# A change to a kernel

A Trainium2 kernel in Tile for eight cores. Each change is traced through the code before it is run; then its result is given, and at the end why.

## The inputs

From the reference program:

~~~python
kernel_name = 'mk_xattn_ffn_d1_seqx_r4_ae4b90'
~~~

The reference program's inputs, by name, type and shape, before any split over the cores:

~~~text
x: bfloat16 [4, 512, 512]
ctx_512: bfloat16 [4, 512, 128]
L0_xattn_W0: bfloat16 [8, 128, 64]
L0_xattn_a_self0: bfloat16 [8, 64]
L0_xattn_a_neigh0: bfloat16 [8, 64]
L0_xattn_b0: bfloat16 [8, 64]
L0_xattn_W1: bfloat16 [8, 512, 64]
L0_xattn_a_self1: bfloat16 [8, 64]
L0_xattn_a_neigh1: bfloat16 [8, 64]
L0_xattn_b1: bfloat16 [8, 64]
L0_ffn_W1: bfloat16 [2048, 512]
L0_ffn_W2: bfloat16 [512, 2048]
~~~

## The kernel

This version passes the check below.

~~~python
from contextlib import ExitStack
from concourse import bass, mybir, masks
from concourse.libnrt import PhysicalAddress
from concourse.replica_groups import get_hbm_peer, logical_to_physical_core_id
from concourse.kernels.custom_comms.operand import get_peer_info
F32 = mybir.dt.float32
BF16 = mybir.dt.bfloat16
FP16 = mybir.dt.float16
U16 = mybir.dt.uint16
ALU = mybir.AluOpType
ACTF = mybir.ActivationFunctionType
AX = mybir.AxisListType
Pool = mybir.EngineType.Pool
H, FO, N, DFF = 8, 64, 512, 2048
MASK_VAL = -1.0e10
def input_shard_spec():
    return {
        "x": (("core_a", "core_b"), "hbm", None),
        "ctx_512": (("core_a", "core_b"), None, None),
        "L0_ffn_W1": (("core_a", "core_b", "hbm"), None),
        "L0_ffn_W2": (None, ("core_a", "core_b", "hbm")),
    }
def _rank_pa(arm, r):
    base = arm.logical - arm.logical % 8
    phys = logical_to_physical_core_id(base + r, arm.node_id_4)
    return PhysicalAddress.from_phys(phys, node_id=arm.node_id_4)
def kernel(tc, ins, outs):
    nc = tc.nc
    out = outs[0]
    x, ctx = ins["x"], ins["ctx_512"]
    W0, W1 = ins["L0_xattn_W0"], ins["L0_xattn_W1"]
    E = mybir.EngineType
    with ExitStack() as es:
        es.enter_context(tc.manual_schedule(engines={E.PE, E.Activation, E.DVE, E.Pool}))
        cst = es.enter_context(tc.sbuf_pool(name="cst", bufs=1))
        wk = es.enter_context(tc.sbuf_pool(name="wk", bufs=2))
        ps = es.enter_context(tc.psum_pool(name="ps", bufs=2))
        def misc(shape, dt, name, tag="misc"):
            return ps.tile(shape, dt, name=name, tag=tag, bufs=2 if tag in ("pt", "misc") else 1)
        xr = cst.tile([128, 2, 512], BF16, name="xr")
        cx = cst.tile([128, 4, 128], BF16, name="cx")
        w0 = cst.tile([128, H, FO], BF16, name="w0")
        w1 = cst.tile([128, 4, H, FO], BF16, name="w1")
        avec = [cst.tile([8, 128], BF16, name=f"avec{l}") for l in range(2)]
        brow = [cst.tile([1, 512], BF16, name=f"brow{l}") for l in range(2)]
        f1s = cst.tile([128, 2, 512], BF16, name="f1s")
        f2s = cst.tile([128, 4, 256], BF16, name="f2s")
        def load_a(eng, l, i):
            k = ("a_self", "a_neigh")[i] + str(l)
            eng.dma_start(out=avec[l][4 * i : 4 * i + 4, :], in_=ins["L0_xattn_" + k].rearrange("(k h) o -> k (h o)", k=4))
        def load_b(eng, l):
            eng.dma_start(out=brow[l][:], in_=ins[f"L0_xattn_b{l}"].rearrange("h o -> (h o)").unsqueeze(0))
        nc.sync.dma_start(out=w0[:], in_=W0.rearrange("h f o -> f h o"))
        load_a(nc.scalar, 0, 0)
        nc.sync.dma_start(out=cx[:], in_=ctx[0].rearrange("(t p) d -> p t d", p=128))
        load_a(nc.scalar, 0, 1)
        nc.sync.dma_start(out=xr[:], in_=x[0].rearrange("(t p) d -> p t d", p=128))
        for kt in range(4):
            nc.sync.dma_start(
                out=w1[:, kt], in_=W1[:, kt * 128 : (kt + 1) * 128, :].rearrange("h f o -> f h o")
            )
        load_b(nc.sync, 0)
        load_a(nc.sync, 1, 0)
        load_a(nc.sync, 1, 1)
        nc.sync.dma_start(out=f1s[:], in_=ins["L0_ffn_W1"].rearrange("(t p) d -> p t d", p=128))
        nc.sync.dma_start(out=f2s[:], in_=ins["L0_ffn_W2"].rearrange("(t p) f -> p t f", p=128))
        load_b(nc.sync, 1)
        sp_pid = nc.sync.partition_id()
        identf = cst.tile([128, 128], F32, name="identf")
        masks.make_identity(nc, identf[:])
        wz = cst.tile([128, 512], BF16, name="wz")
        nc.vector.memset(wz[:], 0.0)
        half = nc.vector.partition_id() & 1
        def warm(n, tag="misc"):
            w = misc([128, 512], F32, "warm", tag)
            for _ in range(n):
                nc.tensor.matmul(w[:], lhsT=wz[:, 0:128], rhs=wz[:], start=True, stop=True)
        warm(8)
        identb = cst.tile([128, 128], BF16, name="identb")
        nc.vector.tensor_copy(out=identb[:], in_=identf[:])
        nidentb = cst.tile([128, 128], BF16, name="nidentb")
        nc.vector.tensor_scalar_mul(out=nidentb[:], in0=identf[:], scalar1=-1.0)
        idq = identf[:].rearrange("p (q r) -> p r q", q=4)
        rowm = cst.tile([128, 4], F32, name="rowm")
        nc.vector.tensor_reduce(out=rowm[:], in_=idq[:, 0:4, :], axis=AX.X, op=ALU.add)
        mcN = cst.tile([128, 2], F32, name="mcN")
        nc.vector.tensor_add(out=mcN[:, 0:1], in0=rowm[:, 1:2], in1=rowm[:, 3:4])
        nc.vector.tensor_add(out=mcN[:, 1:2], in0=rowm[:, 0:1], in1=rowm[:, 2:3])
        nrowm = cst.tile([128, 4], F32, name="nrowm")
        nc.vector.tensor_scalar_mul(out=nrowm[:], in0=rowm[:], scalar1=-1.0)
        hmask = cst.tile([128, 4, H], F32, name="hmask")
        nc.gpsimd.memset(hmask[:], 0.0)
        for kb in range(4):
            for lo in (0, 64):
                h = 2 * kb + lo // 64
                nc.gpsimd.memset(hmask[lo : lo + 64, kb, h : h + 1], 1.0)
        phalf = cst.tile([128, 1], F32, name="phalf")
        nc.gpsimd.memset(phalf[:], 0.5)
        mhalf = cst.tile([128, 2], F32, name="mhalf")
        nc.gpsimd.memset(mhalf[:], -0.5)
        was = []
        for l in range(2):
            wa_ = cst.tile([128, (1, 4)[l], 4, 32], BF16, name=f"wa{l}")
            nc.gpsimd.memset(wa_[:], 0.0)
            was.append(wa_)
        onesrow = cst.tile([1, 128], BF16, name="onesrow")
        nc.gpsimd.memset(onesrow[:], 1.0)
        feats_ = []
        for l in range(2):
            ft = cst.tile([128, 4, H, FO + 1], BF16, name=f"feat{l}")
            nc.gpsimd.memset(ft[:, :, :, FO : FO + 1], 1.0)
            feats_.append(ft)
        onesf = cst.tile([128, 128], F32, name="onesf")
        nc.gpsimd.memset(onesf[:], 1.0)
        mone = cst.tile([128, 1], F32, name="mone")
        nc.gpsimd.memset(mone[:], -1.0)
        nmagic = cst.tile([128, 1], F32, name="nmagic")
        nc.gpsimd.memset(nmagic[:], -192.0)
        magic = cst.tile([128, 1], F32, name="magic")
        nc.gpsimd.memset(magic[:], 1536.0)
        identh = cst.tile([128, 128], FP16, name="identh")
        nc.gpsimd.tensor_copy(out=identh[:], in_=identf[:])
        psum_my = cst.tile([128, 2], F32, name="psum_my")
        psum_all = cst.tile([128, 8, 2], F32, name="psum_all")
        q1my = cst.tile([128, 4 * 256], BF16, name="q1my")
        q2my = cst.tile([128, 2 * 512], BF16, name="q2my")
        q1 = cst.tile([128, 8, 4 * 256], BF16, name="q1")
        q2 = cst.tile([128, 8, 2 * 512], BF16, name="q2")
        hT = [cst.tile([128, 4, 128], BF16, name=f"hT{t}") for t in range(4)]
        obuf = [cst.tile([128, 512], BF16, name=f"obuf{t}") for t in range(2)]
        gbuf = [cst.tile([128, 8, 512], BF16, name=f"gbuf{t}") for t in range(2)]
        cc = es.enter_context(
            tc.collective(
                replica_groups=[list(range(8))],
                shared_outs=[psum_all[:], q1[:], q2[:], hT[2][:], hT[3][:], gbuf[0][:], gbuf[1][:]],
                sems=8,
            )
        )
        s_sum, s_q1, s_q2, s_h0, s_h1, s_g0, s_g1, s_g2 = cc.sems
        st = wk.tile([128, 2, 6], F32, name="st")
        mv = cst.tile([128, 2, 2], F32, name="mv")
        ve = cst.tile([128, 2], F32, name="ve")
        rs = cst.tile([128, 2], F32, name="rs")
        nB = cst.tile([128, 2, 512], F32, name="nB")
        adj = cst.tile([128, 2, 512], F32, name="adj")
        def ln_stats(t):
            nc.vector.bn_stats(out=st[:, t, :], in_=xr[:, t, :])
        def ln_rs():
            for t in range(2):
                nc.vector.bn_aggr(out=mv[:, t, :], in_=st[:, t, :])
            nc.vector.tensor_scalar_add(out=ve[:], in0=mv[:, :, 1], scalar1=1e-5)
            nc.gpsimd.tensor_tensor(out=rs[:], in0=ve[:], in1=mhalf[:], op=ALU.pow)
        def mask_term(t):
            for hf in range(2):
                src = (half * 256) if hf == 0 else (256 - half * 256)
                nc.vector.tensor_scalar(
                    out=adj[:, t, hf * 256 : hf * 256 + 256], in0=xr[:, t, bass.ds(src, 256)],
                    scalar1=mv[:, t, 0:1], scalar2=rs[:, t : t + 1], op0=ALU.subtract, op1=ALU.mult,
                )
            nc.vector.tensor_scalar(
                out=nB[:, t, :], in0=adj[:, t, :], scalar1=1.0, scalar2=MASK_VAL,
                op0=ALU.subtract, op1=ALU.mult,
            )
        def amat_t(l):
            pa_ = misc([128, 8], BF16, "pa_", "av")
            nc.tensor.transpose(pa_[:], avec[l][:], identb[0:8, 0:8])
            return pa_
        def amat(l, pa_):
            acol = cst.tile([128, 8], F32, name=f"acol{l}")
            nc.vector.tensor_copy(out=acol[:], in_=pa_[:])
            a = cst.tile([128, 4, 2, H], BF16, name=f"amat{l}")
            for sn in range(2):
                nc.vector.scalar_tensor_tensor(
                    out=a[:, :, sn, :], in0=acol[:, 4 * sn : 4 * sn + 4].unsqueeze(2).to_broadcast([128, 4, H]),
                    scalar=(-1.0, 1.0)[sn], in1=hmask[:], op0=ALU.mult, op1=ALU.mult,
                )
            return a
        def fold_t(wblks, tag):
            pw = misc([128, len(wblks), 4, 128], BF16, "pw", tag)
            for i, w in enumerate(wblks):
                for b in range(4):
                    nc.tensor.transpose(pw[:, i, b, :], w[:, b * 128 : (b + 1) * 128], identb[:])
            return pw
        def fold_e(pw, n):
            wT = wk.tile([128, n, 4, 128], BF16, name="wT", tag=f"wT{n}")
            nc.scalar.copy(out=wT[:], in_=pw[:])
            return wT
        def fold_m(wT, n, a, tag):
            pf = misc([128, n, 2, H], F32, "pf", tag)
            for k in range(n):
                for kb in range(4):
                    nc.tensor.matmul(
                        pf[:, k].rearrange("p s h -> p (s h)"), lhsT=wT[:, k, kb, :],
                        rhs=a[:, kb].rearrange("p s h -> p (s h)"), start=(kb == 0), stop=(kb == 3),
                    )
            return pf
        def fold_w(l, k0, n, pf):
            for k in range(n):
                nc.vector.tensor_copy(
                    out=was[l][:, k0 + k, :, 0:4].rearrange("p q (g s) -> p s g q", s=2),
                    in_=pf[:, k].rearrange("p s (g q) -> p s g q", g=2),
                )
        cxT = cst.tile([128, 4, 128], BF16, name="cxT")
        pa0 = amat_t(0)
        pw0 = fold_t([w0[:].rearrange("p h o -> p (h o)")], "pp")
        amat0 = amat(0, pa0)
        wT0 = fold_e(pw0, 1)
        pc = misc([128, 4, 128], BF16, "pc", "misc")
        for jt in range(4):
            nc.tensor.transpose(pc[:, jt, :], cx[:, jt, :], identb[:])
        nc.vector.tensor_copy(out=cxT[:, 0:2, :], in_=pc[:, bass.ds(half * 2, 2), :])
        nc.vector.tensor_copy(out=cxT[:, 2:4, :], in_=pc[:, bass.ds(2 - half * 2, 2), :])
        pf0 = fold_m(wT0, 1, amat0, "pp")
        fold_w(0, 0, 1, pf0)
        warm(2, "misc")
        class Gat:
            def __init__(self, l, rowsT, wts):
                self.l, self.rowsT, self.wts, self.wa = l, rowsT, wts, was[l]
                self.kn = len(wts)
                self.feat = feats_[l]
                self.avt = {}
                self.sl = cst.tile([128, 2, 2, 128], BF16, name=f"sl{l}")
                self.nrow = cst.tile([128, 4, 128], BF16, name=f"nrow{l}")
            def rows_m(self, t0, t1, tag="misc", p=None):
                p = misc([128, t1 - t0, 128], F32, "prw", tag) if p is None else p
                for t in range(t0, t1):
                    for k in range(self.kn):
                        nc.tensor.matmul(
                            p[:, t - t0, :], lhsT=self.wa[:, k].rearrange("p q r -> p (q r)"), rhs=self.rowsT(t, k),
                            start=(k == 0), stop=(k == self.kn - 1),
                        )
                return t0, t1, p
            def rows_e(self, t0, t1, p):
                self.rows_n(t0, t1, p)
                if t0 < 2:
                    self.rows_s(t0, min(t1, 2), p)
            def rows_n(self, t0, t1, p):
                nc.scalar.activation(
                    out=self.nrow[:, t0:t1, :], in_=p[:, :, :], func=ACTF.Identity, scale=mcN[:, 0:1], bias=mcN[:, 1:2]
                )
            def rows_s(self, t0, te, p, o=0):
                for g in range(2):
                    nc.vector.tensor_scalar(
                        out=self.sl[:, g, t0:te, :], in0=p[:, o : o + te - t0, :], scalar1=rowm[:, 2 * g : 2 * g + 1],
                        scalar2=nrowm[:, 2 * g + 1 : 2 * g + 2], op0=ALU.mult, op1=ALU.add,
                    )
            def feats_m(self, jt, tag="misc", p=None):
                p = misc([128, 512], F32, "pft", tag) if p is None else p
                for k in range(self.kn):
                    nc.tensor.matmul(p[:, :], lhsT=self.rowsT(jt, k), rhs=self.wts[k], start=(k == 0), stop=False)
                nc.tensor.matmul(p[:, :], lhsT=onesrow[:], rhs=brow[self.l][:], start=False, stop=True)
                return jt, p
            def feats_e(self, jt, p):
                nc.scalar.copy(out=self.feat[:, jt, :, 0:FO], in_=p[:, :].rearrange("p (h o) -> p h o", h=H))
            def tmm(self, s):
                it, hp = s // 4, s % 4
                pt = ps.tile([128, 2, 512], F32, name="pt", tag="pt")
                for hh in range(2):
                    h = 2 * hp + hh
                    g, q = h // 4, h % 4
                    nc.tensor.matmul(
                        pt[:, hh, :], lhsT=self.sl[32 * q : 32 * q + 32, g, it, :],
                        rhs=self.nrow[32 * q : 32 * q + 32].rearrange("k a b -> k (a b)"), start=True, stop=True,
                    )
                return pt
            def relu(self, pt):
                lk = wk.tile([128, 2, 512], BF16, name="lk", tag="lk")
                nc.scalar.activation(out=lk[:], in_=pt[:], func=ACTF.Relu, scale=0.8)
                return lk
            def acc(self, pt, lk):
                for hh in range(2):
                    nc.tensor.matmul(pt[:, hh, :], lhsT=nidentb[:], rhs=lk[:, hh, :], start=False, stop=True, skip_group_check=True)
            def ttr(self, s, pt):
                e = wk.tile([128, 2, 512], F32, name="e", tag="e", bufs=3)
                mn = wk.tile([128, 2], F32, name="mn", tag="mn", bufs=4)
                for hh in range(2):
                    nc.vector.tensor_tensor_reduce(
                        out=e[:, hh, :], in0=nB[:, s // 4, :], in1=pt[:, hh, :], scale=1.0, scalar=3.0e38,
                        op0=ALU.add, op1=ALU.min, accum_out=mn[:, hh : hh + 1],
                    )
                return e, mn
            def sub(self, e, mn):
                d = wk.tile([128, 2, 512], F32, name="d", tag="d")
                for hh in range(2):
                    nc.gpsimd.tensor_scalar(
                        out=d[:, hh, :], in0=e[:, hh, :], scalar1=-1.0, scalar2=mn[:, hh : hh + 1],
                        op0=ALU.mult, op1=ALU.add,
                    )
                return d
            def exp(self, d):
                p = wk.tile([128, 2, 4, 128], BF16, name="p", tag="p")
                pf = p[:].rearrange("p a b c -> p a (b c)")
                if isinstance(d, tuple):
                    e, mn = d
                    for hh in range(2):
                        nc.scalar.activation(out=pf[:, hh], in_=e[:, hh, :], func=ACTF.Exp, scale=-1.0, bias=mn[:, hh : hh + 1])
                else:
                    nc.scalar.activation(out=pf, in_=d[:], func=ACTF.Exp)
                return p
            def trans(self, p, tag="pp", heads=(0, 1)):
                pp = misc([128, 2, 4, 128], BF16, "pp", tag)
                self.trans_h(pp, p, heads)
                return pp
            def trans_h(self, pp, p, heads):
                for hh in heads:
                    for jb in range(4):
                        nc.tensor.transpose(pp[:, hh, jb, :], p[:, hh, jb, :], identb[:])
            def evac(self, pp, act):
                pT = wk.tile([128, 2, 4, 128], BF16, name="pT", tag="pT", bufs=3)
                if act is None:
                    return pT
                if act:
                    nc.scalar.copy(out=pT[:], in_=pp[:])
                else:
                    nc.vector.tensor_copy(out=pT[:], in_=pp[:])
                return pT
            def av(self, s, pT, tag="av", heads=(0, 1)):
                it, hp = s // 4, s % 4
                if hp % 2 == 0:
                    self.avt[it, hp // 2] = misc([128, 4, FO + 1], F32, "avt", tag)
                for hh in heads:
                    h = 2 * hp + hh
                    for jb in range(4):
                        nc.tensor.matmul(
                            self.avt[it, hp // 2][:, h % 4, :], lhsT=pT[:, hh, jb, :], rhs=self.feat[:, jb, h, :],
                            start=(jb == 0), stop=(jb == 3),
                        )
            def epiA(self, it, g):
                a = self.avt.pop((it, g))
                rc = wk.tile([128, 4], F32, name="rc", tag="rc")
                v = wk.tile([128, 4, FO], F32, name="v", tag="v")
                nc.vector.reciprocal(out=rc[:], in_=a[:, :, FO])
                nc.vector.tensor_mul(
                    out=v[:], in0=a[:, :, 0:FO], in1=rc[:].unsqueeze(2).to_broadcast([128, 4, FO])
                )
                m = wk.tile([128, 256], F32, name="m", tag="m")
                nc.vector.tensor_scalar_min(out=m[:], in0=v[:].rearrange("p h o -> p (h o)"), scalar1=0.0)
                return it, g, v, m
            def epiB(self, it, g, v, m):
                nc.scalar.activation(out=m[:], in_=m[:], func=ACTF.Exp)
            def epiC(self, it, g, v, m):
                ho = wk.tile([128, 256], BF16 if self.l == 0 else F32, name="ho", tag=f"ho{self.l}")
                nc.vector.scalar_tensor_tensor(
                    out=ho[:], in0=m[:], scalar=-1.0, in1=v[:].rearrange("p h o -> p (h o)"), op0=ALU.add, op1=ALU.max
                )
                return it, g, ho
            def run(self, done, hooks, act_evac=()):
                P = 8
                pt, lk, dd, pp, tp, pT = {}, {}, {}, {}, {}, {}
                ep, nxt = None, []
                def hook(s, place):
                    for f in hooks.get((s, place), ()):
                        f()
                pt[0] = self.tmm(0)
                pt[1] = self.tmm(1)
                for s in range(-1, P - 1):
                    late, prev = [], nxt
                    nxt = []
                    lk[s + 1] = self.relu(pt[s + 1])
                    hook(s, "r")
                    if s == P - 2:
                        self.epiB(*ep)
                    if 0 <= s - 1:
                        pp[s - 1] = self.exp(dd.pop(s - 1))
                    hook(s, 0)
                    if 0 <= s - 2:
                        pT[s - 2] = self.evac(tp.pop(s - 2), (s - 2) in act_evac)
                    if s == P - 2:
                        late, nxt = done(*self.epiC(*ep))
                        ep = None
                    self.acc(pt[s + 1], lk.pop(s + 1))
                    em = self.ttr(s + 1, pt.pop(s + 1))
                    dd[s + 1] = em if s + 1 == P - 1 else self.sub(*em)
                    if 2 <= s + 2 < P:
                        pt[s + 2] = self.tmm(s + 2)
                    if 0 <= s - 2:
                        self.av(s - 2, pT.pop(s - 2))
                    if ep:
                        self.epiB(*ep)
                        late, nxt = done(*self.epiC(*ep))
                        ep = None
                    hook(s, 1)
                    for f in prev:
                        f()
                    hook(s, 2)
                    if 0 <= s - 1:
                        tp[s - 1] = self.trans(pp.pop(s - 1))
                    if 0 <= s - 2 and (s - 2) % 2 == 1:
                        ep = self.epiA((s - 2) // 4, ((s - 2) % 4) // 2)
                    for f in late:
                        f()
                    hook(s, 3)
                assert ep is None
                p6 = self.exp(dd.pop(6))
                p7 = self.exp(dd.pop(7))
                t6 = self.trans(p6, "misc")
                hook("d", 0)
                pT5 = self.evac(tp.pop(5), False)
                for f in nxt:
                    f()
                self.av(5, pT5)
                hook("d", 1)
                t7 = self.trans(p7)
                pT6 = self.evac(t6, False)
                hook("d", 2)
                pT7 = self.evac(t7, None)
                nc.vector.tensor_copy(out=pT7[:, 0], in_=t7[:, 0])
                nc.scalar.copy(out=pT7[:, 1], in_=t7[:, 1])
                hook("d", 3)
                ep = self.epiA(1, 0)
                hook("d", 4)
                self.av(6, pT6, "misc")
                self.av(7, pT7)
                self.epiB(*ep)
                hook("d", 5)
                ep2 = self.epiA(1, 1)
                c = self.epiC(*ep)
                self.epiB(*ep2)
                late, nxt = done(*c)
                hook("d", 6)
                for f in late:
                    f()
                c = self.epiC(*ep2)
                late2, nxt2 = done(*c)
                for f in nxt + late2 + nxt2:
                    f()
        box = {}
        def put(key, f, *a):
            def g():
                box[key] = f(*a)
            return g
        def put2(key, f, *a):
            def g(x):
                box[key] = f(x, *a)
            return g
        def use(key, f):
            def g():
                r = box.pop(key)
                f(*r) if isinstance(r, tuple) else f(r)
            return g
        g0 = Gat(0, lambda jt, k: cxT[:, jt, :], [w0[:].rearrange("p h o -> p (h o)")])
        r0 = g0.rows_m(0, 4, "pt")[2]
        w1f = [w1[:, k].rearrange("p h o -> p (h o)") for k in range(4)]
        pw01 = fold_t(w1f[0:2], "misc")
        nc.scalar.activation(
            out=g0.nrow[:, 0:2, :], in_=r0[:, 0:2, :], func=ACTF.Identity, scale=mcN[:, 0:1], bias=mcN[:, 1:2]
        )
        g0.rows_s(0, 1, r0)
        nc.vector.tensor_scalar(
            out=g0.nrow[:, 2:4, :], in0=r0[:, 2:4, :], scalar1=mcN[:, 0:1], scalar2=mcN[:, 1:2], op0=ALU.mult, op1=ALU.add
        )
        ln_stats(0)
        ln_stats(1)
        ln_rs()
        g0.rows_s(1, 2, r0, 1)
        mask_term(0)
        wmean = cst.tile([128, 2], F32, name="wmean")
        wscale = cst.tile([128, 2], F32, name="wscale")
        fws = (f1s[:].rearrange("p t d -> p (t d)"), f2s[:].rearrange("p t d -> p (t d)"))
        qw = [cst.tile([128, 1024], BF16, name=f"qw{i}") for i in range(2)]
        absw = [cst.tile([128, 1024], BF16, name=f"absw{i}") for i in range(2)]
        def abs_v(i):
            nc.vector.tensor_scalar(
                out=absw[i][:].bitcast(U16), in0=fws[i].bitcast(U16), scalar1=0x7FFF, scalar2=None, op0=ALU.bitwise_and
            )
        def abs_m():
            p = misc([128, 2], F32, "pabs")
            for i in range(2):
                for b in range(8):
                    nc.tensor.matmul(p[:, i : i + 1], lhsT=absw[i][:, b * 128 : (b + 1) * 128], rhs=feats_[0][:, 0, 0, FO : FO + 1], start=(b == 0), stop=(b == 7))
            return p
        def abs_e(p):
            nc.vector.tensor_copy(out=psum_my[:], in_=p[:])
        def gather_sums():
            inc = cc.remote_dma_broadcast_einops(
                psum_all[:], psum_my[:], remote_sem=s_sum, repeat="R p c -> S p R c"
            )
            cc.wait_inc(s_sum, inc, acquire=[psum_all[:]])
        def means_m():
            pt_ = misc([128, 16], F32, "pt_")
            nc.tensor.matmul(pt_[:], lhsT=onesf[:], rhs=psum_all[:].rearrange("p r c -> p (r c)"), start=True, stop=True)
            return pt_
        def means_e(pt_):
            nc.vector.tensor_reduce(out=wmean[:], in_=pt_[:].rearrange("p (r c) -> p c r", c=2), axis=AX.X, op=ALU.add)
            nc.vector.tensor_scalar(out=wmean[:], in0=wmean[:], scalar1=1.0 / (DFF * 512), scalar2=1e-5, op0=ALU.mult, op1=ALU.max)
            nc.vector.reciprocal(out=wscale[:], in_=wmean[:])
        def scale_w(i):
            nc.gpsimd.tensor_scalar(out=qw[i][:], in0=fws[i], scalar1=wscale[:, i : i + 1], scalar2=192.0, op0=ALU.mult, op1=ALU.add)
        def quant_c(i):
            nc.vector.tensor_scalar(out=qw[i][:], in0=qw[i][:], scalar1=191.0, scalar2=193.0, op0=ALU.max, op1=ALU.min)
        def quant_t(i, tag):
            pq = misc([128, 8, 128], BF16, "pq", tag)
            for b in range(8):
                o = (b % 2) * 512 + (b // 2) * 128 if i == 0 else (b % 4) * 256 + (b // 4) * 128
                nc.tensor.transpose(pq[:, b, :], qw[i][:, o : o + 128], identb[:])
            return i, pq
        def quant_e(i, pq):
            pqf = pq[:].rearrange("p a b -> p (a b)")
            if i == 0:
                nc.scalar.activation(out=q1my[:], in_=pqf, func=ACTF.Identity, bias=nmagic[:])
            else:
                nc.vector.tensor_scalar_add(out=q2my[:], in0=pqf, scalar1=-192.0)
        def send_w(i):
            full, sem = ((q1, s_q1), (q2, s_q2))[i]
            inc = cc.remote_dma_broadcast_einops(full[:], (q1my, q2my)[i][:], remote_sem=sem, repeat="R p c -> S p R c")
            cc.wait_inc(sem, inc, acquire=[full[:]])
        def pair_send(dst, src, sem):
            for arm in tc.SwitchCoreId([Pool], n=128):
                p = get_hbm_peer(arm.pa)
                cc.remote_dma(dst, src, remote_sem=sem, pid=p.peer_pid, routing_id=p.peer_routing_id, dma_engine_mask=p.peer_dma_mask)
            cc.wait_inc(sem, 16, acquire=[dst])
        def done0(it, g, ho):
            def late():
                ph = misc([128, 2, 128], BF16, "ph")
                for k in range(2):
                    nc.tensor.transpose(ph[:, k, :], ho[:, k * 128 : (k + 1) * 128], identb[:])
                box["ph", g] = ph
            def nxt():
                nc.vector.tensor_copy(out=hT[it][:, 2 * g : 2 * g + 2, :], in_=box.pop(("ph", g))[:])
                if g == 1:
                    pair_send(hT[2 + it][:], hT[it][:], (s_h0, s_h1)[it])
            return [late], [nxt]
        g1 = Gat(1, lambda jt, k: hT[jt][:, k, :], w1f)
        def f0m(j, tag="misc"):
            return put(("f0", j), g0.feats_m, j, tag)
        def f0e(j):
            return use(("f0", j), g0.feats_e)
        def drain0():
            X = ps.tile([128, 2, 512], F32, name="X", tag="pt")
            box["r02"] = [g1.rows_m(t, t + 1, p=X[:, 1, t * 128 : t * 128 + 128].unsqueeze(1)) for t in (0, 2)]
            box["fx"] = g1.feats_m(0, p=X[:, 0, :])
        def drain0_e():
            r0, r2 = box["r02"]
            g1.rows_n(*r0)
            g1.rows_n(*r2)
            g1.feats_e(*box.pop("fx"))
        amat1 = []
        f0m(0)()
        g0.run(
            done0,
            {
                (-1, "r"): [f0m(1, "av"), lambda: warm(1, "misc")],
                (-1, 1): [f0e(0), lambda: amat1.append(amat(1, amat_t(1)))],
                (0, "r"): [f0e(1), lambda: box.__setitem__("wT01", fold_e(pw01, 2))],
                (0, 1): [f0m(2), lambda: mask_term(1)],
                (0, 3): [f0m(3, "av")],
                (1, "r"): [f0e(2)],
                (1, 1): [f0e(3), use("wT01", lambda w: put("p01", fold_m, w, 2, amat1[0], "misc")())],
                (1, 3): [use("p01", lambda pf: fold_w(1, 0, 2, pf)), put("w23", fold_t, w1f[2:4], "misc")],
                (2, 1): [use("w23", put2("wT23", fold_e, 2)), lambda: abs_v(0), lambda: abs_v(1)],
                (2, 3): [use("wT23", lambda w: put("p23", fold_m, w, 2, amat1[0], "misc")()), put("abs", abs_m)],
                (3, 1): [use("p23", lambda pf: fold_w(1, 2, 2, pf)), use("abs", abs_e), gather_sums],
                (6, 1): [put("mean", means_m)],
                ("d", 0): [lambda: warm(2, "pt"), use("mean", means_e), lambda: scale_w(0), lambda: scale_w(1)],
                ("d", 4): [lambda: drain0()],
                ("d", 5): [lambda: warm(1, "av"), put("f2", g1.feats_m, 2, "pt")],
                ("d", 6): [lambda: drain0_e()],
            },
        )
        r1 = g1.rows_m(1, 2, "pp")
        g1.rows_s(0, 1, box.pop("r02")[0][2])
        g1.rows_n(*r1)
        use("f2", g1.feats_e)()
        warm(2, "misc")
        r3 = g1.rows_m(3, 4, "av")
        g1.rows_n(*r3)
        g1.rows_s(1, 2, r1[2])
        quant_c(0)
        quant_c(1)
        x1 = cst.tile([128, 2, 512], F32, name="x1")
        fs = [dict() for _ in range(2)]
        for it in range(2):
            for nm, w in (("st", 12), ("mx", 4), ("mv", 2), ("nm", 1), ("ve", 1), ("rs", 1), ("t2", 5),
                          ("tm", 1), ("sc", 1), ("bi", 1), ("dq", 1), ("ham", 8), ("hm", 1), ("sc2", 1), ("dq2", 1)):
                fs[it][nm] = cst.tile([128, w], F32, name=f"f{nm}{it}")
            fs[it]["xq"] = cst.tile([128, 512], FP16, name=f"xq{it}")
            fs[it]["xqT"] = cst.tile([128, 4, 128], BF16, name=f"xqT{it}")
            fs[it]["hs"] = cst.tile([128, DFF], F32, name=f"hs{it}")
            fs[it]["hq"] = cst.tile([128, DFF], FP16, name=f"hq{it}")
            fs[it]["hqT"] = cst.tile([128, 16, 128], BF16, name=f"hqT{it}")
        def done1(it, g, ho):
            f, o = fs[it], g * 256
            nc.vector.tensor_tensor_reduce(
                out=x1[:, it, o : o + 256], in0=xr[:, it, o : o + 256], in1=ho[:], scale=1.0, scalar=-3.0e38,
                op0=ALU.add, op1=ALU.max, accum_out=f["mx"][:, g : g + 1],
            )
            x_stats(it, g)
            if (it, g) != (1, 1):
                x_min(it, g)
            return [], []
        def x_stats(it, g):
            nc.vector.bn_stats(out=fs[it]["st"][:, 6 * g : 6 * g + 6], in_=x1[:, it, g * 256 : g * 256 + 256])
        def x_min(it, g):
            nc.vector.tensor_reduce(out=fs[it]["mx"][:, 2 + g : 3 + g], in_=x1[:, it, g * 256 : g * 256 + 256], axis=AX.X, op=ALU.min)
        CL = 1e-5 / 127.0
        def pre_a(it):
            f = fs[it]
            nc.vector.bn_aggr(out=f["mv"][:], in_=f["st"][:].rearrange("p (c s) -> p c s", s=6))
            nc.vector.tensor_scalar(out=f["ve"][:], in0=f["mv"][:, 1:2], scalar1=1e-5, scalar2=CL * CL, op0=ALU.add, op1=ALU.mult)
            nc.gpsimd.tensor_tensor(out=f["t2"][:, 4:5], in0=f["ve"][:], in1=phalf[:], op=ALU.pow)
        def pre_a2(it):
            f = fs[it]
            if it:
                x_min(it, 1)
            nc.vector.tensor_scalar(
                out=f["t2"][:, 0:4], in0=f["mx"][:], scalar1=f["mv"][:, 0:1], scalar2=1.0 / 127.0, op0=ALU.subtract, op1=ALU.mult
            )
            nc.vector.tensor_scalar_mul(out=f["nm"][:], in0=f["mv"][:, 0:1], scalar1=-1.0)
        def pre_b(it):
            f = fs[it]
            nc.vector.tensor_reduce(out=f["tm"][:], in_=f["t2"][:], axis=AX.X, op=ALU.max, apply_absolute_value=True)
        def pre_b2(it):
            f = fs[it]
            nc.vector.reciprocal(out=f["sc"][:], in_=f["tm"][:])
            nc.vector.tensor_scalar(out=f["bi"][:], in0=f["sc"][:], scalar1=f["nm"][:], scalar2=1536.0, op0=ALU.mult, op1=ALU.add)
        def pre_x(it):
            f = fs[it]
            if it:
                nc.vector.tensor_scalar(out=f["xq"][:], in0=x1[:, it, :], scalar1=f["sc"][:], scalar2=f["bi"][:], op0=ALU.mult, op1=ALU.add)
            else:
                nc.scalar.activation(out=f["xq"][:], in_=x1[:, it, :], func=ACTF.Identity, scale=f["sc"][:], bias=f["bi"][:])
        def pre_d(it):
            f = fs[it]
            e = nc.gpsimd
            e.tensor_tensor(out=f["rs"][:], in0=f["t2"][:, 4:5], in1=mone[:], op=ALU.pow)
            e.tensor_scalar(out=f["dq"][:], in0=f["tm"][:], scalar1=f["rs"][:], scalar2=wmean[:, 0:1], op0=ALU.mult, op1=ALU.mult)
            e.tensor_scalar(out=f["dq"][:], in0=f["dq"][:], scalar1=CL, scalar2=None, op0=ALU.mult)
        def pre_t(it):
            px = misc([128, 4, 128], FP16, "px")
            for k in range(4):
                nc.tensor.transpose(px[:, k, :], fs[it]["xq"][:, k * 128 : (k + 1) * 128], identh[:])
            return it, px
        def pre_e(it, px):
            nc.vector.tensor_scalar(out=fs[it]["xqT"][:], in0=px[:], scalar1=1536.0, scalar2=127.0, op0=ALU.subtract, op1=ALU.min)
        q1v = q1[:].rearrange("p r (k f) -> p r k f", k=4)
        def silu_table():
            t = wk.tile([128, 1], F32, name="tbl")
            nc.scalar.activation(out=t[:], in_=mone[:], func=ACTF.Silu)
        def up(it, c):
            f = fs[it]
            if it:
                p = misc([128, 512], F32, "pu", ("misc", "misc", "pp", "av")[c])
            else:
                if c % 2 == 0:
                    f["pm"] = ps.tile([128, 2, 512], F32, name="pm", tag="pt")
                p = f["pm"][:, c % 2, :]
            f["pm", c] = p
            for k in range(4):
                nc.tensor.matmul(p[:, :], lhsT=f["xqT"][:, k, :], rhs=q1v[:, 2 * c : 2 * c + 2, k, :], start=(k == 0), stop=(k == 3))
        def silu(it, c):
            f = fs[it]
            nc.scalar.activation(out=f["hs"][:, c * 512 : (c + 1) * 512], in_=f["pm", c][:, :], func=ACTF.Silu, scale=f["dq"][:])
        def absmax(it, c):
            f = fs[it]
            nc.vector.tensor_reduce(out=f["ham"][:, c : c + 1], in_=f["hs"][:, c * 512 : (c + 1) * 512], axis=AX.X, op=ALU.max, apply_absolute_value=True)
        def chain_a(it):
            f = fs[it]
            nc.vector.tensor_reduce(out=f["ham"][:, 4:5], in_=f["ham"][:, 0:3], axis=AX.X, op=ALU.max)
            nc.vector.tensor_scalar_max(out=f["ham"][:, 4:5], in0=f["ham"][:, 4:5], scalar1=1e-5)
        def chain_b(it):
            f = fs[it]
            nc.vector.tensor_scalar(out=f["hm"][:], in0=f["ham"][:, 3:4], scalar1=f["ham"][:, 4:5], scalar2=1.0 / 127.0, op0=ALU.max, op1=ALU.mult)
            nc.vector.reciprocal(out=f["sc2"][:], in_=f["hm"][:])
        def requant(it, c, act):
            f = fs[it]
            o = slice(c * 512, (c + 1) * 512)
            if act:
                nc.scalar.activation(out=f["hq"][:, o], in_=f["hs"][:, o], func=ACTF.Identity, scale=f["sc2"][:], bias=magic[:])
            else:
                nc.vector.tensor_scalar(out=f["hq"][:, o], in0=f["hs"][:, o], scalar1=f["sc2"][:], scalar2=1536.0, op0=ALU.mult, op1=ALU.add)
        def down_t(it, c):
            f = fs[it]
            pg = misc([128, 4, 128], FP16, "pg", ("misc", "misc", "pp", "misc")[c])
            for b in range(4):
                nc.tensor.transpose(pg[:, b, :], f["hq"][:, (c * 4 + b) * 128 : (c * 4 + b + 1) * 128], identh[:])
            f["pg", c] = pg
        def down_e(it, c):
            f = fs[it]
            nc.vector.tensor_scalar(out=f["hqT"][:, c * 4 : c * 4 + 4, :], in0=f.pop(("pg", c))[:], scalar1=1536.0, scalar2=127.0, op0=ALU.subtract, op1=ALU.min)
        def down(it, c):
            f = fs[it]
            if c == 0:
                f["po"] = misc([128, 512], F32, "po", "pt")
            for lo, hi in ((0, 512),) if c < 3 or it == 0 else ((0, 256), (256, 512)):
                for b in range(4):
                    kk = c * 4 + b
                    nc.tensor.matmul(
                        f["po"][:, lo:hi], lhsT=f["hqT"][:, kk, :], rhs=q2[:, kk // 2, (kk % 2) * 512 + lo : (kk % 2) * 512 + hi],
                        start=(kk == 0), stop=(kk == 15), skip_group_check=True,
                    )
        def finish_d(it):
            f = fs[it]
            nc.vector.tensor_scalar(out=f["dq2"][:], in0=f["hm"][:], scalar1=wmean[:, 1:2], scalar2=None, op0=ALU.mult)
        def finish(it, lo, hi, sem):
            f = fs[it]
            nc.vector.scalar_tensor_tensor(out=obuf[it][:, lo:hi], in0=f["po"][:, lo:hi], scalar=f["dq2"][:], in1=x1[:, it, lo:hi], op0=ALU.mult, op1=ALU.add)
            dst = gbuf[it][:, :, lo:hi]
            for arm in tc.SwitchCoreId([Pool], n=256):
                r = arm.logical % 8
                if r == 0:
                    tot = sum(get_peer_info(_rank_pa(arm, k), arm.pa).peer_dma_mask.bit_count() for k in range(1, 8))
                    cc.wait_inc(sem, tot, acquire=[dst])
                else:
                    p = get_peer_info(arm.pa, _rank_pa(arm, 0))
                    cc.remote_dma(dst[:, r, :], obuf[it][:, lo:hi], remote_sem=sem, pid=p.peer_pid, routing_id=p.peer_routing_id, dma_engine_mask=p.peer_dma_mask)
            of = out.rearrange("b (u t p) d -> t p (b u) d", t=2, p=128)[it]
            with tc.If(sp_pid == 0):
                nc.sync.dma_start(out=of[:, 0, lo:hi], in_=obuf[it][:, lo:hi])
                nc.sync.dma_start(out=of[:, 1:8, lo:hi], in_=dst[:, 1:8, :])
        g1.run(
            done1,
            {
                (-1, "r"): [put("f1", g1.feats_m, 1)],
                (-1, 1): [lambda: warm(1, "av")],
                (0, "r"): [use("f1", g1.feats_e)],
                (0, 1): [put("f3", g1.feats_m, 3)],
                (1, "r"): [use("f3", g1.feats_e)],
                (2, 3): [put("q0", quant_t, 0, "misc")],
                (3, 0): [use("q0", quant_e), lambda: send_w(0)],
                (3, 3): [put("q1", quant_t, 1, "misc")],
                (4, 0): [use("q1", quant_e), lambda: send_w(1)],
                ("d", 0): [lambda: pre_a(0)],
                ("d", 1): [lambda: pre_a2(0)],
                ("d", 2): [lambda: pre_b(0)],
                ("d", 3): [lambda: pre_b2(0), lambda: pre_x(0), lambda: pre_d(0)],
                ("d", 5): [put("x0", pre_t, 0)],
                ("d", 6): [use("x0", pre_e), lambda: silu_table(), lambda: up(0, 0), lambda: up(0, 1), lambda: up(0, 2), lambda: up(0, 3)],
            },
            act_evac=(1,),
        )
        pre_a(1)
        silu(0, 0)
        silu(0, 1)
        pre_a2(1)
        pre_b(1)
        pre_b2(1)
        pre_x(1)
        pre_d(1)
        pre_e(*pre_t(1))
        absmax(0, 0)
        silu(0, 2)
        silu(0, 3)
        absmax(0, 1)
        for c in range(4):
            up(1, c)
        absmax(0, 2)
        chain_a(0)
        silu(1, 0)
        silu(1, 1)
        absmax(0, 3)
        chain_b(0)
        requant(0, 0, False)
        requant(0, 1, True)
        down_t(0, 0)
        down_t(0, 1)
        requant(0, 2, False)
        requant(0, 3, True)
        down_e(0, 0)
        down_e(0, 1)
        down_t(0, 2)
        down_t(0, 3)
        silu(1, 2)
        down(0, 0)
        down(0, 1)
        down_e(0, 2)
        absmax(1, 0)
        down_e(0, 3)
        silu(1, 3)
        absmax(1, 1)
        down(0, 2)
        down(0, 3)
        absmax(1, 2)
        chain_a(1)
        absmax(1, 3)
        chain_b(1)
        finish_d(0)
        requant(1, 0, False)
        requant(1, 1, True)
        down_t(1, 0)
        down_e(1, 0)
        requant(1, 2, False)
        down_t(1, 1)
        requant(1, 3, True)
        down_e(1, 1)
        down(1, 0)
        down_t(1, 2)
        down_e(1, 2)
        finish(0, 0, 512, s_g0)
        down(1, 1)
        down_t(1, 3)
        down_e(1, 3)
        finish_d(1)
        down(1, 2)
        down(1, 3)
        finish(1, 0, 256, s_g1)
        finish(1, 256, 512, s_g2)
~~~

## The check

Each version is built for the chip and then run in the instruction-level simulator with its race detector on. The run must end, and the outputs must be finite and agree with the reference within bounds. A version can fail by a data race, a semaphore race, a deadlock, NaN or inf, wrong values, a read of memory that it has not written, or a refusal by the build. The simulator fills memory that was never written with NaN and refuses most reads of bytes that still belong to an earlier tile. Tile gives a tile its slot at its first write; tiles of one tag take their slots in the order in which the code first writes them, while other ready work may be reordered; a deadlock over slots is found when the kernel is built.

## Change 1, to the kernel above

~~~diff
--- before.py
+++ after.py
@@ -219,7 +219,7 @@
                 self.kn = len(wts)
                 self.feat = feats_[l]
                 self.avt = {}
-                self.sl = cst.tile([128, 2, 2, 128], BF16, name=f"sl{l}")
+                self.sl = [cst.tile([128, 2, 128], BF16, name=f"sl{l}{g}") for g in range(2)]
                 self.nrow = cst.tile([128, 4, 128], BF16, name=f"nrow{l}")
             def rows_m(self, t0, t1, tag="misc", p=None):
                 p = misc([128, t1 - t0, 128], F32, "prw", tag) if p is None else p
@@ -238,10 +238,10 @@
                 nc.scalar.activation(
                     out=self.nrow[:, t0:t1, :], in_=p[:, :, :], func=ACTF.Identity, scale=mcN[:, 0:1], bias=mcN[:, 1:2]
                 )
-            def rows_s(self, t0, te, p, o=0):
-                for g in range(2):
+            def rows_s(self, t0, te, p, o=0, groups=(0, 1)):
+                for g in groups:
                     nc.vector.tensor_scalar(
-                        out=self.sl[:, g, t0:te, :], in0=p[:, o : o + te - t0, :], scalar1=rowm[:, 2 * g : 2 * g + 1],
+                        out=self.sl[g][:, t0:te, :], in0=p[:, o : o + te - t0, :], scalar1=rowm[:, 2 * g : 2 * g + 1],
                         scalar2=nrowm[:, 2 * g + 1 : 2 * g + 2], op0=ALU.mult, op1=ALU.add,
                     )
             def feats_m(self, jt, tag="misc", p=None):
@@ -259,7 +259,7 @@
                     h = 2 * hp + hh
                     g, q = h // 4, h % 4
                     nc.tensor.matmul(
-                        pt[:, hh, :], lhsT=self.sl[32 * q : 32 * q + 32, g, it, :],
+                        pt[:, hh, :], lhsT=self.sl[g][32 * q : 32 * q + 32, it, :],
                         rhs=self.nrow[32 * q : 32 * q + 32].rearrange("k a b -> k (a b)"), start=True, stop=True,
                     )
                 return pt
@@ -414,13 +414,17 @@
                 self.epiB(*ep)
                 hook("d", 5)
                 ep2 = self.epiA(1, 1)
+                self.epiB(*ep2)
+                hook("d", "e")
                 c = self.epiC(*ep)
-                self.epiB(*ep2)
+                hook("d", 6)
+                if self.l:
+                    c2 = self.epiC(*ep2)
                 late, nxt = done(*c)
-                hook("d", 6)
+                hook("d", 7)
                 for f in late:
                     f()
-                c = self.epiC(*ep2)
+                c = c2 if self.l else self.epiC(*ep2)
                 late2, nxt2 = done(*c)
                 for f in nxt + late2 + nxt2:
                     f()
@@ -439,20 +443,16 @@
                 f(*r) if isinstance(r, tuple) else f(r)
             return g
         g0 = Gat(0, lambda jt, k: cxT[:, jt, :], [w0[:].rearrange("p h o -> p (h o)")])
-        r0 = g0.rows_m(0, 4, "pt")[2]
+        rb = g0.rows_m(0, 2, "av")[2]
+        r0 = g0.rows_m(0, 4, "pp")
         w1f = [w1[:, k].rearrange("p h o -> p (h o)") for k in range(4)]
+        ln_stats(0)
+        g0.rows_s(0, 2, rb, groups=(0,))
+        g0.rows_n(*r0)
         pw01 = fold_t(w1f[0:2], "misc")
-        nc.scalar.activation(
-            out=g0.nrow[:, 0:2, :], in_=r0[:, 0:2, :], func=ACTF.Identity, scale=mcN[:, 0:1], bias=mcN[:, 1:2]
-        )
-        g0.rows_s(0, 1, r0)
-        nc.vector.tensor_scalar(
-            out=g0.nrow[:, 2:4, :], in0=r0[:, 2:4, :], scalar1=mcN[:, 0:1], scalar2=mcN[:, 1:2], op0=ALU.mult, op1=ALU.add
-        )
-        ln_stats(0)
         ln_stats(1)
         ln_rs()
-        g0.rows_s(1, 2, r0, 1)
+        g0.rows_s(0, 2, rb, groups=(1,))
         mask_term(0)
         wmean = cst.tile([128, 2], F32, name="wmean")
         wscale = cst.tile([128, 2], F32, name="wscale")
@@ -536,13 +536,14 @@
             g1.feats_e(*box.pop("fx"))
         amat1 = []
         f0m(0)()
+        warm(2, "pt")
         g0.run(
             done0,
             {
-                (-1, "r"): [f0m(1, "av"), lambda: warm(1, "misc")],
-                (-1, 1): [f0e(0), lambda: amat1.append(amat(1, amat_t(1)))],
-                (0, "r"): [f0e(1), lambda: box.__setitem__("wT01", fold_e(pw01, 2))],
-                (0, 1): [f0m(2), lambda: mask_term(1)],
+                (-1, "r"): [f0m(1, "av"), lambda: warm(2, "pp")],
+                (-1, 1): [f0e(0), lambda: warm(1, "pp")],
+                (0, "r"): [lambda: warm(1, "pp"), f0e(1), lambda: box.__setitem__("wT01", fold_e(pw01, 2))],
+                (0, 1): [f0m(2), lambda: mask_term(1), lambda: amat1.append(amat(1, amat_t(1)))],
                 (0, 3): [f0m(3, "av")],
                 (1, "r"): [f0e(2)],
                 (1, 1): [f0e(3), use("wT01", lambda w: put("p01", fold_m, w, 2, amat1[0], "misc")())],
@@ -550,11 +551,12 @@
                 (2, 1): [use("w23", put2("wT23", fold_e, 2)), lambda: abs_v(0), lambda: abs_v(1)],
                 (2, 3): [use("wT23", lambda w: put("p23", fold_m, w, 2, amat1[0], "misc")()), put("abs", abs_m)],
                 (3, 1): [use("p23", lambda pf: fold_w(1, 2, 2, pf)), use("abs", abs_e), gather_sums],
+                **{(k, "r"): [lambda: warm(1, "misc")] for k in range(3, 7)},
                 (6, 1): [put("mean", means_m)],
                 ("d", 0): [lambda: warm(2, "pt"), use("mean", means_e), lambda: scale_w(0), lambda: scale_w(1)],
                 ("d", 4): [lambda: drain0()],
                 ("d", 5): [lambda: warm(1, "av"), put("f2", g1.feats_m, 2, "pt")],
-                ("d", 6): [lambda: drain0_e()],
+                ("d", 7): [lambda: drain0_e()],
             },
         )
         r1 = g1.rows_m(1, 2, "pp")
@@ -584,9 +586,12 @@
                 out=x1[:, it, o : o + 256], in0=xr[:, it, o : o + 256], in1=ho[:], scale=1.0, scalar=-3.0e38,
                 op0=ALU.add, op1=ALU.max, accum_out=f["mx"][:, g : g + 1],
             )
-            x_stats(it, g)
-            if (it, g) != (1, 1):
+            if it == 0:
+                x_stats(it, g)
                 x_min(it, g)
+            elif g == 1:
+                x_stats(1, 0)
+                x_stats(1, 1)
             return [], []
         def x_stats(it, g):
             nc.vector.bn_stats(out=fs[it]["st"][:, 6 * g : 6 * g + 6], in_=x1[:, it, g * 256 : g * 256 + 256])
@@ -601,6 +606,7 @@
         def pre_a2(it):
             f = fs[it]
             if it:
+                x_min(it, 0)
                 x_min(it, 1)
             nc.vector.tensor_scalar(
                 out=f["t2"][:, 0:4], in0=f["mx"][:], scalar1=f["mv"][:, 0:1], scalar2=1.0 / 127.0, op0=ALU.subtract, op1=ALU.mult
@@ -714,17 +720,19 @@
                 (-1, 1): [lambda: warm(1, "av")],
                 (0, "r"): [use("f1", g1.feats_e)],
                 (0, 1): [put("f3", g1.feats_m, 3)],
-                (1, "r"): [use("f3", g1.feats_e)],
                 (2, 3): [put("q0", quant_t, 0, "misc")],
                 (3, 0): [use("q0", quant_e), lambda: send_w(0)],
                 (3, 3): [put("q1", quant_t, 1, "misc")],
                 (4, 0): [use("q1", quant_e), lambda: send_w(1)],
-                ("d", 0): [lambda: pre_a(0)],
+                **{(k, "r"): [lambda: warm(1, "misc")] for k in range(2, 7)},
+                (1, "r"): [use("f3", g1.feats_e)],
+                ("d", 0): [lambda: warm(2, "pt"), lambda: pre_a(0)],
                 ("d", 1): [lambda: pre_a2(0)],
                 ("d", 2): [lambda: pre_b(0)],
                 ("d", 3): [lambda: pre_b2(0), lambda: pre_x(0), lambda: pre_d(0)],
                 ("d", 5): [put("x0", pre_t, 0)],
-                ("d", 6): [use("x0", pre_e), lambda: silu_table(), lambda: up(0, 0), lambda: up(0, 1), lambda: up(0, 2), lambda: up(0, 3)],
+                ("d", "e"): [lambda: warm(2, "av"), lambda: silu_table(), use("x0", pre_e)],
+                ("d", 6): [ lambda: up(0, 0), lambda: up(0, 1), lambda: up(0, 2), lambda: up(0, 3)],
             },
             act_evac=(1,),
         )
@@ -736,37 +744,40 @@
         pre_b2(1)
         pre_x(1)
         pre_d(1)
-        pre_e(*pre_t(1))
         absmax(0, 0)
+        px1 = pre_t(1)
         silu(0, 2)
         silu(0, 3)
+        pre_e(*px1)
         absmax(0, 1)
-        for c in range(4):
-            up(1, c)
         absmax(0, 2)
         chain_a(0)
-        silu(1, 0)
-        silu(1, 1)
         absmax(0, 3)
         chain_b(0)
+        up(1, 0)
+        up(1, 1)
+        up(1, 2)
+        silu(1, 0)
         requant(0, 0, False)
         requant(0, 1, True)
+        silu(1, 1)
         down_t(0, 0)
+        requant(0, 2, False)
+        down_e(0, 0)
+        up(1, 3)
+        requant(0, 3, True)
         down_t(0, 1)
-        requant(0, 2, False)
-        requant(0, 3, True)
-        down_e(0, 0)
+        silu(1, 2)
         down_e(0, 1)
+        down(0, 0)
         down_t(0, 2)
+        absmax(1, 0)
+        silu(1, 3)
+        down_e(0, 2)
+        down(0, 1)
         down_t(0, 3)
-        silu(1, 2)
-        down(0, 0)
-        down(0, 1)
-        down_e(0, 2)
-        absmax(1, 0)
+        absmax(1, 1)
         down_e(0, 3)
-        silu(1, 3)
-        absmax(1, 1)
         down(0, 2)
         down(0, 3)
         absmax(1, 2)
@@ -774,22 +785,22 @@
         absmax(1, 3)
         chain_b(1)
         finish_d(0)
+        finish_d(1)
         requant(1, 0, False)
         requant(1, 1, True)
         down_t(1, 0)
+        requant(1, 2, False)
         down_e(1, 0)
-        requant(1, 2, False)
         down_t(1, 1)
         requant(1, 3, True)
         down_e(1, 1)
         down(1, 0)
         down_t(1, 2)
+        finish(0, 0, 512, s_g0)
         down_e(1, 2)
-        finish(0, 0, 512, s_g0)
         down(1, 1)
         down_t(1, 3)
         down_e(1, 3)
-        finish_d(1)
         down(1, 2)
         down(1, 3)
         finish(1, 0, 256, s_g1)
~~~

### Trace

1. The diff, hunk by hunk.
   - `sl` becomes two tiles `[128, 2, 128]`, one per head group; `rows_s` gains `groups`, and `tmm` indexes `self.sl[g]`.
   - The drain of `run` moves `epiB(*ep2)` up, adds hooks `("d","e")` and `("d",7)`, and for `l=1` calls `epiC(*ep2)` before `done`.
   - Start-up for layer 0: `rb` (tag `av`) and `r0` (tag `pp`) replace one `pt` tile; `rows_n` writes all of `nrow`.
   - g0 hooks: extra `warm` calls on `pp` and `misc`, with the `misc` ones at `(k,"r")` for k = 3..6, and a `warm(2, "pt")` just before `g0.run`; `amat_t(1)` moves to `(0,1)` and `drain0_e` to `("d",7)`.
   - `done1`, `pre_a2`: the statistics and minimum of tile 1 move later.
   - g1 hooks: `warm` on `misc` at `(k,"r")`, k = 2..6, plus `pt` and `av` warms; `pre_e`, `silu_table` and `up(0,·)` are rearranged.
   - FFN tail: reordered calls over tags `misc`, `pp`, `av`, `pt`.

2. The PSUM slots: `pt` 2 slots of 2 banks, `misc` 2 of one bank, `pp` 1, `av` 1, which is 4+2+1+1 = 8 banks. No tag is added and no moved tile is larger than its tag's slot, so space is unchanged. A first write to a tag must wait for all readers of the tile leaving that slot.

3. `sl` split. Writers are `out=self.sl[g][:, t0:te, :]`; the read is `self.sl[g][32*q : 32*q+32, it, :]`. For layer 0, `rows_s(0, 2, rb, groups=(0,))` and later `groups=(1,)` fill both tiles for `it` 0 and 1 before `tmm(0)`. For layer 1, `rows_s(0,1,...)` and `rows_s(1,2,...)` fill both. Operand partitions of `lhsT` and `rhs` still start at the same 32q. Closed.

4. Start-up. Can `rb` on `av` or `r0` on `pp` block? `pa0` in `av` is read by `amat(0, pa0)`, and `pf0` in `pp` by `fold_w(0, 0, 1, pf0)`, both already queued and independent of later PE work. `rows_n(*r0)` reads four rows from a tile of shape `[128, 4, 128]`, so the shapes match. `f0m(1,"av")` waits for `rows_s` group 1 on DVE, which needs only `rb`. Ahead of it in the queue are `ln_stats`, `rows_s` group 0 and `ln_rs`, none of which waits for later PE work. Closed.

5. g0, s = -1 and 0. `misc` holds `pw01` and `f0(0)`. The new warms use `pp`, free after `rows_n`; `trans(0)` takes `pp` only at s=1. `amat_t(1)` at `(0,1)` takes `av` after `f0e(1)` at `(0,"r")`. `f0m(3,"av")` then waits for the `acol` copy on DVE, which depends only on that transpose. `amat1[0]` is appended at `(0,1)` and first used at `(1,1)`. Closed.

6. g0, `misc` at s=2 to 3. At `(2,1)` `fold_e` reads `w23`, freeing its slot. At `(2,3)` two `misc` tiles are written: `put("p23", fold_m, w, 2, amat1[0], "misc")` and `put("abs", abs_m)`, where `abs_m` calls `misc([128, 2], F32, "pabs")` with the default tag. Both slots are now occupied. Their only readers are at `(3,1)`: `use("p23", ... fold_w(1, 2, 2, pf))` and `use("abs", abs_e)`, both `nc.vector.tensor_copy`.

7. The new `(3,"r")` hook is `warm(1,"misc")`: a third `misc` tile. Its first matmul needs `fold_w(1, 2, 2, pf)` or `abs_e` finished. Is that reachable? At s=3 the code order is `relu(4)`, hook `(3,"r")`, `exp(2)`, `evac(1)`, `self.acc(pt[4], ...)`, `self.ttr(4, ...)`, `sub`, `tmm(5)`, `av(1)`, hook `(3,1)`. On PE, `warm` comes before `acc(4)`. On DVE, `ttr(4)` comes before `fold_w`. `ttr(4)` reads `pt[4]`, which `acc(4)` accumulates into. The ring is: warm awaits `fold_w`; `fold_w` stands behind `ttr(4)`; `ttr(4)` awaits `acc(4)`; `acc(4)` stands behind warm.

8. Could the queues be reordered to break the ring? The kernel enters `tc.manual_schedule(engines={E.PE, E.Activation, E.DVE, E.Pool})`, so PE and DVE are both named as engines whose order the code gives. The Trainium skill's PSUM page says VectorE's queue is strict FIFO and that MATMULs start and complete in program order; the hardware therefore does not pull `acc(4)` past `warm`. Only a scheduler free to move PE or DVE work could break it.

9. Does the old code meet the same shape? At `(-1,"r")` the old `warm(1,"misc")` also met two occupied slots, but the freeing reader was `f0e(0)` on ACT, behind only `relu(0)`, whose input `tmm(0)` was already issued. At the drain, `t6 = self.trans(p6, "misc")` meets `mean` and `ph`; `means_e` on DVE needs only the earlier `means_m`. Neither closes a ring. The one at s=3 is new.

10. The other g0 warms. k=4: `p23` and `pabs` are read at `(3,1)`. k=5: only `ph` of s=4 is live. k=6: `misc` is clear until `mean` at `(6,1)`. These close.

11. g1. k=2: free. k=3: `q0` alone is live. k=4: `q1` alone, since `q0` was read at `(3,0)`. In the drain, `warm(2,"av")` follows `epiA(1,0)`, the last reader of `av`. `misc` then holds the second head group's `avt` and `px`; the former is read by `epiA(1,1)` before `("d","e")`. `up(0,·)` takes two `pt` tiles after `warm(2,"pt")` has ended. `ho1` has two slots for `c` and `c2`. Closed.

12. FFN tail. `px1` is read by `pre_e(*px1)` before `up(1,0)`; `down_t(0,0)` follows `silu(1,0)`; `down_t(0,1)` follows `silu(1,1)`; `down_t(0,2)` on `pp` follows `silu(1,2)`. `finish_d(1)` moves to after `chain_b(1)`, which wrote `hm`. `x_min(1,0)` precedes the read of `mx` in `pre_a2(1)`. Closed.

13. Forecast: the ring of step 7 should be met first, as a slot deadlock over `misc` while the kernel is built, on the schedule the code fixes. No race, shape or value fault was found elsewhere. The remaining doubt is whether PE work could be moved past the blocked `warm`.

Verdict before the run: it deadlocks (chance of passing: 9 in 100).

### Result

The version deadlocked.

~~~text
concourse.bass_interp.DeadlockException: Deadlock detected!
Tile warm_472 (needed by I-473, InstMatmult from kernel.py::77) is waiting for a slot of tag 'misc' of pool 'ps' (bufs=2); all of that tag's slots are held by pabs_453, pf_444.
If the tiles on a line above must be live at the same time, raise bufs= for their tag or give some of them another tag.
Core 0, ins I-478, InstMatmult from kernel.py::272 deadlocked waiting for instruction I-473, InstMatmult from kernel.py::77 to start in instruction I-478
Core 0, ins I-479, InstMatmult from kernel.py::272 deadlocked waiting for instruction I-478, InstMatmult from kernel.py::272 to start in instruction I-479
Core 0, ins I-482, InstCustomDveAnt from kernel.py::277 deadlocked waiting for instruction I-479, InstMatmult from kernel.py::272 to complete in instruction I-482
Core 0, ins I-482, InstCustomDveAnt from kernel.py::277 deadlocked waiting for instruction I-478, InstMatmult from kernel.py::272 to complete in instruction I-482
Core 0, ins I-483, InstCustomDveAnt from kernel.py::277 deadlocked waiting for instruction I-482, InstCustomDveAnt from kernel.py::277 to start in instruction I-483
Core 0, ins I-485, InstTensorScalarPtr from kernel.py::285 deadlocked waiting for instruction I-482, InstCustomDveAnt from kernel.py::277 to complete in instruction I-485
Core 0, ins I-486, InstTensorScalarPtr from kernel.py::285 deadlocked waiting for instruction I-483, InstCustomDveAnt from kernel.py::277 to complete in instruction I-486
Core 0, ins I-486, InstTensorScalarPtr from kernel.py::285 deadlocked waiting for instruction I-485, InstTensorScalarPtr from kernel.py::285 to start in instruction I-486
Core 0, ins I-488, InstMatmult from kernel.py::261 deadlocked waiting for 
~~~

## Trying a fix

Step 7 found this ring: warm_472 (I-473) is the (3,"r") warm, pf_444 and pabs_453 hold both misc slots, I-478 and I-479 are acc(4), I-482 and I-483 ttr(4). That warm needs a tag whose readers precede acc(4): pt, freed by ttr(3).

~~~diff
--- before.py
+++ after.py
@@ -552,5 +552,6 @@
                 (2, 3): [use("wT23", lambda w: put("p23", fold_m, w, 2, amat1[0], "misc")()), put("abs", abs_m)],
                 (3, 1): [use("p23", lambda pf: fold_w(1, 2, 2, pf)), use("abs", abs_e), gather_sums],
-                **{(k, "r"): [lambda: warm(1, "misc")] for k in range(3, 7)},
+                (3, "r"): [lambda: warm(1, "pt")],
+                **{(k, "r"): [lambda: warm(1, "misc")] for k in range(4, 7)},
                 (6, 1): [put("mean", means_m)],
                 ("d", 0): [lambda: warm(2, "pt"), use("mean", means_e), lambda: scale_w(0), lambda: scale_w(1)],
~~~

At (3,"r") pt holds pt[4] and the slot of pt[3], whose readers relu(3) and ttr(3) are queued in s=2 and need no later matmul. The warm has no reader, so tmm(5) gets a slot after it. No tag or bank is added. Warms 4 to 6 and those of g1 each meet at most one live misc tile. A later fault hidden by the early stop, in the drains or the FFN tail, is the main risk. Chance of passing: 88 in 100.

The patched version passed the check.

The run confirms that the build no longer stops at the s=3 warm and that no second fault was hidden behind it; the patched version was not run on a chip. The patch cures the fault for the check and keeps every warm of the change. `acc(4)` now stands behind a warm that waits for `ttr(3)`.

## Why change 1 failed

The rule comes from the code and the message: under `manual_schedule` for PE and DVE, a tile that finds every slot of its tag held must not precede work on its own queue that the freeing readers of all those slots stand behind. Before the change no `misc` tile was first written between `(2,3)` and the two readers at `(3,1)`. The next was `ph`, late in s=4, so no `misc` tile after those two stood in front of `acc(4)` on PE.

On a chip. The build stops while the instructions are being ordered, so no program exists and nothing reaches a chip.

The trace in hindsight. The forecast of a deadlock was right, and step 7 decided it, with the two tiles of step 6 holding the slots. The message stops before it reaches `fold_w`, so that last link rests on the code order.

The result settles the doubt of step 8: the PE order was kept, since the `acc` matmul waits for the warm to start. Step 10's closing of k=4 to 6 agrees with the patched version, which keeps those warms on `misc`. Steps 3 to 5, 11 and 12 found no fault, and the patched version passes with the lines they cover in place.

To carry over. When the first write of a tile is added or moved under a manual schedule, a filler matmul's included, list the tiles holding its tag's slots at that point. Check that a slot is free, or that one is freed by readers that wait, directly or through another engine's queue, for nothing queued behind the new write. A held slot whose reader does wait for such work is harmless while another slot is free, as with `ph` at the `(5,"r")` warm.
